# A change to a kernel

A Trainium2 kernel in raw Bass. Each change is traced through the code before it is run; then its result is given, and at the end why.

## The inputs

The reference program's inputs, by name, type and shape:

~~~text
x: float32 [32, 64, 128]
ctx_1024: float32 [32, 1601, 128]
mask_BxS2_bf1: bool [32, 1601]
L0_xattn_self_out_w: float32 [128, 128]
L0_xattn_self_out_b: float32 [128]
L0_xattn_cross_in_w: float32 [384, 128]
L0_xattn_cross_in_b: float32 [384]
L0_xattn_cross_out_w: float32 [128, 128]
L0_xattn_cross_out_b: float32 [128]
L0_xattn_ln1_g: float32 [128]
L0_xattn_ln1_b: float32 [128]
L0_xattn_ln2_g: float32 [128]
L0_xattn_ln2_b: float32 [128]
L0_xattn_ln3_g: float32 [128]
L0_xattn_ln3_b: float32 [128]
L0_xattn_ffn_w1: float32 [512, 128]
L0_xattn_ffn_b1: float32 [512]
L0_xattn_ffn_w2: float32 [128, 512]
L0_xattn_ffn_b2: float32 [128]
L0_attn_Wq: float32 [128, 128]
L0_attn_Wk: float32 [128, 128]
L0_attn_Wv: float32 [128, 128]
L0_attn_Wo: float32 [128, 128]
L0_attn_fmq_w: float32 [16, 16]
L0_attn_fmq_b: float32 [16]
L0_attn_fmk_w: float32 [16, 16]
L0_attn_fmk_b: float32 [16]
L0_attn_rms_w: float32 [16]
L0_ffn_Wr: float32 [128, 8]
L0_ffn_br: float32 [8]
L0_ffn_W1: float32 [8, 128, 192]
L0_ffn_b1: float32 [8, 192]
L0_ffn_W2: float32 [8, 192, 128]
L0_ffn_b2: float32 [8, 128]
L1_xattn_Wq: float32 [1024, 128]
L1_xattn_Wkv: float32 [2048, 128]
L1_xattn_Wout: float32 [128, 1024]
L1_xattn_b_out: float32 [128]
L1_attn_wq: float32 [128, 128]
L1_attn_bq: float32 [128]
L1_attn_wk: float32 [128, 128]
L1_attn_bk: float32 [128]
L1_attn_wv: float32 [128, 128]
L1_attn_bv: float32 [128]
L1_attn_wg: float32 [128, 128]
L1_attn_bg: float32 [128]
L1_attn_wo: float32 [128, 128]
L1_attn_bo: float32 [128]
L1_attn_wd: float32 [16, 128]
L1_attn_bd: float32 [16]
L1_attn_gamma: float32 [128]
L1_attn_beta: float32 [128]
L1_ffn_Wr: float32 [128, 8]
L1_ffn_br: float32 [8]
L1_ffn_W1: float32 [8, 128, 512]
L1_ffn_b1: float32 [8, 512]
L1_ffn_W2: float32 [8, 128, 512]
L1_ffn_b2: float32 [8, 512]
L1_ffn_W3: float32 [8, 512, 128]
L1_ffn_b3: float32 [8, 128]
~~~

## The kernel

This version passes the check below. Parts that the changes do not touch are left out, as marked.

~~~python
from contextlib import ExitStack
import numpy as np
import concourse.bass as bass
from concourse import mybir
P = 128
B, L, D = 32, 64, 128
S = 1601
PAIRS = B // 2
G = 4
GROUPS = PAIRS // G
H = 16
HD = D // H
# ... lines 13 to 15 left out
XD = 64
# ... lines 17 to 19 left out
E = 8
F0 = 512
F1 = 192
F2 = 512
U1 = E * F1 // P
FT = F2 // P
# ... lines 26 to 29 left out
GONE = -1.0e30
# ... lines 31 to 39 left out
AX = mybir.AxisListType.X
STAGES = 8
def layout(items):
    at, n = {}, 0
    for name, w in items:
        at[name] = (n, w)
# ... lines 46 to 56 left out
R_AT, R_N = layout(R_ITEMS)
# ... lines 58 to 108 left out
    t["dist"] = np.clip(np.arange(L)[None] - (p % L)[:, None], 0, None)
    return np.concatenate([np.asarray(t[n], np.float32).reshape(P, w) for n, w in C_ITEMS], 1)
# ... lines 111 to 117 stand in the diff
        c = Shared()
        c.nc, c.A, c.out = nc, A, out
        c.sem = lambda name: ctx.enter_context(nc.semaphore(name))
        sb = lambda name, shape, dt=F32: ctx.enter_context(nc.sbuf_tensor(name, shape, dt))
        c.ps = ctx.enter_context(nc.psum_tensor("banks", [P, 8, 512], F32))
# ... lines 123 to 127 left out
        c.xT = sb("xT", [P, PAIRS + 1, D])
# ... lines 129 to 131 left out
        c.one = sb("one", [P, 1])
# ... lines 133 to 137 left out
        c.ARENA = 33000
        c.arena = sb("arena", [P, c.ARENA])
        def W(name, a=0, b=None):
            s, n = W_AT[name]
            return c.w[:, s + a:s + (n if b is None else b)]
# ... lines 143 to 145 left out
        def C(name, a=0, b=None):
            s, n = C_AT[name]
            return c.c[:, s + a:s + (n if b is None else b)]
        c.W, c.R, c.C = W, R, C
# ... lines 150 to 157 stand in the diff
            sems = []
            def new_sem(name):
# ... lines 160 to 162 left out
            run_segment(c, [part(c) for part in segment], last=left == 0 or n == len(segments) - 1)
            nc.clear_and_free_semaphores(sems)
            nc.all_engine_barrier()
            if left == 0:
                break
def run_segment(c, parts, last):
# ... lines 169 to 175 stand in the diff
                fn = m.engines.get(kind)
                if fn is None:
                    continue
                for s, v in m.before:
# ... lines 180 to 182 left out
        def _(sp):
            run("sp", sp)
            if last:
                for s, v in before:
                    sp.wait_ge(s, v)
                sp.dma_start(c.out.rearrange("(i b) l d -> (b l) i d", b=2), c.x[:]).then_inc(c.stored, 16)
                sp.wait_ge(c.stored, 16)
        @block.tensor
        def _(pe):
            run("pe", pe)
        @block.vector
        def _(dve):
            run("dve", dve)
        @block.scalar
        def _(act):
            run("act", act)
        @block.gpsimd
        def _(pool):
            run("pool", pool)
class Carver:
    def __init__(self, c):
        self.c, self.at = c, 0
    def f32(self, *shape):
        n = int(np.prod(shape))
        v = self.c.arena[:, self.at:self.at + n]
        self.at += n
        assert self.at <= self.c.ARENA, self.at
        if len(shape) > 1:
            names = "abcdef"[:len(shape)]
            v = v.rearrange(f"p ({' '.join(names)}) -> p {' '.join(names)}", **dict(zip(names[1:], shape[1:])))
        return v
    def bf16(self, *shape):
        return self.two_bytes(BF16, *shape)
    def f16(self, *shape):
        return self.two_bytes(F16, *shape)
# ... lines 218 to 228 left out
def spread(ap, n, axis=2):
    if axis == 2:
        return ap.unsqueeze(2).to_broadcast([P, ap.shape[1], n])
    return ap.unsqueeze(1).to_broadcast([P, n, ap.shape[1]])
def setup(c):
    A = c.A
    m = Stage()
    constant = c.sem("constants_set")
    def sp(eng):
        eng.dma_start(c.w[:], A["weights"]).then_inc(c.loaded, 16)
        eng.dma_start(c.r[:], A["rows"]).then_inc(c.loaded, 16)
        eng.dma_start(c.c[:], A["consts"]).then_inc(c.loaded, 16)
        eng.dma_start(c.x[:], A["x"].rearrange("(i b) l d -> (b l) i d", b=2)).then_inc(c.loaded, 16)
# ... lines 242 to 247 left out
    m.engines = dict(sp=sp, pool=pool)
    m.after = [(c.loaded, 64), (constant, 5)]
# ... lines 250 to 257 left out
class Norm:
    def __init__(self, c, k, name, affine=None):
        self.c, self.affine = c, affine
        self.stats = k.f32(G, 6)
        self.mv = k.f32(G, 2)
        self.rstd = k.f32(G, 1)
        self.s_stats, self.s_mv, self.s_rstd = (c.sem(f"{name}_{n}") for n in ("stats", "mean_var", "rstd"))
        self.log = k.f32(G)
        self.s_log = c.sem(f"{name}_log")
        self.ready = c.sem(f"{name}_ready")
        if affine:
            self.s_n, self.s_g = c.sem(f"{name}_normed"), c.sem(f"{name}_scaled")
    def dve(self, eng, g, src, dst, wait=None):
# ... lines 271 to 278 left out
        last = self.s_n if self.affine else self.ready
# ... lines 280 to 296 left out
class Norms:
    def __init__(self, c, k, name):
        self.c = c
        self.stats, self.mv = k.f32(PAIRS, 6), k.f32(PAIRS, 2)
        self.var, self.rstd = k.f32(PAIRS), k.f32(PAIRS)
        self.s_stats, self.s_mv, self.s_var, self.s_rstd, self.ready = (
            c.sem(f"{name}_{n}") for n in ("stats", "mean_var", "var", "rstd", "normed"))
# ... lines 304 to 326 left out
class Turn:
    def __init__(self, c, name):
        self.c = c
        self.ps, self.ready = c.sem(f"{name}_psum"), c.sem(f"{name}_ready")
# ... lines 331 to 338 left out
class HeadMix:
    def __init__(self, c, k, name):
        self.c = c
        self.spread = k.f32(G, 2, H * L)
        self.pt = k.f32(G, 2 * 512)
        self.vals = k.f32(G, 2 * D)
        n = lambda s: c.sem(f"{name}_{s}")
        self.s_spread, self.s_vps, self.s_vals, self.s_scores = n("keys_spread"), n("values_psum"), n("values"), n("scores")
        self.s_ptps, self.s_pt, self.s_o = n("probs_turned_psum"), n("probs_turned"), n("heads_psum")
# ... lines 348 to 411 left out
def self_attention(c):
    m = Stage()
    k = Carver(c)
    N = PAIRS
    scale = D ** -0.5
# ... lines 417 to 523 left out
    def act(eng):
        def spread_keys(g):
            eng.wait_ge(s["xT"], g + 1)
            for h in range(4):
                eng.activation(keys[:, g * G:(g + 1) * G, :, h, :].rearrange("p i b q -> p (i b) q"),
                               grp(c.xT, g).rearrange("p (x q) -> p x q", q=L), ACT.Copy,
                               scale=c.C("head4")[:, h:h + 1]).then_inc(s["keys"], 1)
# ... lines 531 to 539 left out
        def all_exps(i):
# ... lines 541 to 543 left out
            eng.activation(all_e[:, i % 3, :].rearrange("p (x n) -> p x n", x=2), c.ps[:, bank:bank + 2, :], ACT.Exp,
                           scale=scale).then_inc(s["all_exps"], 1)
# ... lines 546 to 591 left out
    def dve(eng):
# ... lines 593 to 595 left out
        def held(i, h):
            bank = 2 * (i % 2)
            return c.ps[:, bank + h // 8, h % 8 * L:(h % 8 + 1) * L]
        def top(i):
            eng.wait_ge(s["all_exps"], i + 1)
            wait_if(eng, s["marked"], i - 1)
            for h in range(H):
                last = eng.max(m8[:, i % 2, h, :], held(i, h))
# ... lines 604 to 606 left out
        def mark(i):
# ... lines 608 to 610 left out
            for h in range(H):
                last = eng.match_replace(rest_e[:, i % 2, h * L:(h + 1) * L], m8[:, i % 2, h, :], held(i, h), GONE)
# ... lines 613 to 646 left out
    m.engines = dict(pe=pe, dve=dve, act=act, pool=pool)
    m.after = [(s["yT"], GROUPS)]
    return m
def cross_attention_0(c):
    m = Stage()
    scale = HD ** -0.5
# ... lines 653 to 660 left out
    qf, qt = k.f32(4, L), k.f32(4, L)
# ... lines 662 to 665 left out
    lt, unit = k.bf16(2, P), k.bf16(P)
    om, s1, rd = k.f32(4, L), k.f32(L), k.f32(L)
    sem = lambda n: c.sem(f"x0_{n}")
# ... lines 669 to 679 left out
    o_ps, o_masked, s1_made, f_ps, f_rec, f_out = (sem(f"o_{n}") for n in (
        "psum", "masked", "summed", "final_psum", "recip", "out"))
    chunks = [(0, 512), (512, 1024), (1024, 1536), (1536, S)]
    UNITS = 4
    flat = lambda a: a.rearrange("p s q -> p (s q)")
    def later(i, v, by):
        return i + (v + by) // UNITS, (v + by) % UNITS
    def unit_no(i, v):
        return i * UNITS + v
# ... lines 689 to 691 left out
    def sp(eng):
        def load_ctx(i, b):
            bb, made = i * 2 + b, i * 8 + 4 * b - 4
            wait_if(eng, v_ps, made)
            eng.dma_start(ctxT[:, b, :], c.A["ctxT"][bass.ds(bb, 1), :, :].rearrange("o d s -> (o d) s"))\
               .then_inc(ctx_loaded[b], 16)
        def spread_keys(i, b, sh):
            if sh == 0:
                eng.wait_ge(k_split, i * 8 + 4 * b + 4)
            wait_if(eng, st_ps, i * 28 + 14 * b + 7 * sh - 21)
            eng.wait_ge(k4_preset[b], 1)
            for s in (2 * sh, 2 * sh + 1):
                for t, src in ((0, kh), (1, kl), (2, kh)):
                    for rt in range(2):
                        to, at = L * rt + 2 * HD * t, L * rt + 2 * HD * s
                        eng.dma_start(k4[to:to + 2 * HD, b, s, 0:S], src[at:at + 2 * HD, 0:S])\
                           .then_inc(k4_loaded[b][sh], 16)
        load_ctx(0, 0)
        load_ctx(0, 1)
        spread_keys(0, 0, 0)
        spread_keys(0, 0, 1)
        def body(i, more):
            if more:
                load_ctx(i + 1, 0)
            spread_keys(i, 1, 0)
            spread_keys(i, 1, 1)
            if more:
                load_ctx(i + 1, 1)
                spread_keys(i + 1, 0, 0)
                spread_keys(i + 1, 0, 1)
        pairs(eng, body)
# ... lines 723 to 738 left out
            eng.tensor_tensor(flat(qt), flat(qhi), c.C("low").to_broadcast([P, 4 * L]), ALU.mult).then_inc(q_low, 1)
# ... lines 740 to 756 left out
    def pe(eng):
        held = {}
        def take_bank7(until):
            if held["until"] is not None:
                eng.wait_ge(*held["until"])
            held["until"] = until
        def keys(i, b, n):
# ... lines 764 to 767 left out
            eng.matmul(c.ps[:, 7, 0:z - a], c.W("c_wk"), ctxT[:, b, a:z], start=True, stop=True).then_inc(k_ps, 1)
        def values(i, b, n):
            take_bank7((v_made, i * 8 + 4 * b + n + 1))
            for kt in range(4 * n, min(4 * n + 4, KT)):
                w = P if kt < KT - 1 else KL
                mm = eng.matmul(c.ps[0:w, 7, (kt % 4) * P:(kt % 4 + 1) * P], ctxT[:, b, kt * P:kt * P + w],
                                c.W("c_wv"), start=True, stop=True)
            mm.then_inc(v_ps, 1)
# ... lines 776 to 782 stand in the diff
            take_bank7((q4b_made, unit_no(i, v) + 1))
            eng.wait_ge(l_made, unit_no(i, v) + 1)
            for s2 in range(2):
                o = c.ps[:, 7, s2 * P:(s2 + 1) * P]
# ... lines 787 to 797 stand in the diff
                eng.matmul(c.ps[r, 7, at:at + L], c.C(a), s1, start=True, stop=False)
                mm = eng.matmul(c.ps[r, 7, at:at + L], c.C(b), om[:, 3, :], start=False, stop=True)
            mm.then_inc(f_ps, 1)
        def maxima(i, v, a):
            b, sh = v // 2, v % 2
            n = unit_no(i, v)
            if a == 0:
                eng.wait_ge(k4_loaded[b][sh], i * NDMA + NDMA)
                eng.wait_ge(q_spread, i * 4 + 2 * b + 2)
            for rt in range(2):
                wait_if(eng, a_max, n * 14 + 2 * a + rt - 1)
                h = slice(rt * L, rt * L + L)
                if a < 6:
                    s, x = 2 * sh + a // 3, a % 3
                    mm = eng.matmul(c.ps[:, rt, :], q4a[h, b, s, :], k4[h, b, s, x * 512:(x + 1) * 512],
                                    start=True, stop=True)
                else:
                    for s2 in range(2):
                        mm = eng.matmul(c.ps[:, rt, s2 * KL:(s2 + 1) * KL], q4a[h, b, 2 * sh + s2, :],
                                        k4[h, b, 2 * sh + s2, 1536:S], start=True, stop=True)
                mm.then_inc(a_ps, 1)
# ... lines 819 to 867 left out
        maxima(0, 1, 0)
        maxima(0, 1, 1)
        scores(0, 0, 0)
        scores(0, 0, 1)
        def body(i, more):
# ... lines 873 to 904 stand in the diff
        pairs(eng, body)
        final(PAIRS - 1, UNITS - 1)
    def dve(eng):
# ... lines 908 to 914 stand in the diff
            for rt in range(2):
                eng.wait_ge(a_ps, n * 14 + 2 * a + rt + 1)
                if a < 6:
                    o = mxp[:, v % 2, a // 3, rt, a % 3:a % 3 + 1]
                    s = c.ps[:, rt, :]
                else:
                    o = mxp[:, v % 2, :, rt, 3]
                    s = c.ps[:, rt, 0:2 * KL].rearrange("p (s n) -> p s n", n=KL)
                eng.tensor_reduce(o, s, AX, ALU.max).then_inc(a_max, 1)
        def spread_max(i, v):
            n = unit_no(i, v)
            eng.wait_ge(a_max, n * 14 + 14)
            eng.tensor_reduce(mx, mxp[:, v % 2].rearrange("p s r x -> p (s r) x"), AX, ALU.max).then_inc(mx_made, 1)
# ... lines 928 to 930 left out
            eng.tensor_tensor(mxs[:, :, 1], mx, mxs[:, :, 0], ALU.subtract).then_inc(mx_low, 1)
# ... lines 932 to 934 left out
            eng.tensor_tensor(o, c.C("shift").rearrange("p (h d) -> p h d", h=2).unsqueeze(1).to_broadcast([P, 4, 2, HD]),
                              mxs.unsqueeze(3).to_broadcast([P, 4, 2, HD]), ALU.mult).then_inc(l_made, 1)
# ... lines 937 to 943 left out
            eng.tensor_tensor(om[:].rearrange("p h q -> p (h q)"), c.ps[:, 6, 0:4 * L], c.C("diag"),
                              ALU.mult).then_inc(o_masked, 1)
            eng.wait_ge(o_masked, n + 1)
            eng.tensor_reduce(s1, om[:, 0:3, :].rearrange("p h q -> p q h"), AX, ALU.add).then_inc(s1_made, 1)
        def final(i, v):
            n = unit_no(i, v)
            b, r = v // 2, slice(v % 2 * L, v % 2 * L + L)
            eng.wait_ge(f_ps, n + 1)
            eng.reciprocal(rd[r, :], c.ps[r, 7, L:2 * L]).then_inc(f_rec, 1)
            eng.wait_ge(f_rec, n + 1)
            eng.tensor_tensor(c.o[r, i, b * L:(b + 1) * L], c.ps[r, 7, 0:L], rd[r, :], ALU.mult).then_inc(f_out, 1)
        eng.tensor_copy(unit, c.C("ident")).then_inc(unit_made, 1)
        eng.memset(lt.rearrange("p s n -> p (s n)"), 0.0).then_inc(l_zero, 1)
        for b in range(2):
            eng.tensor_copy(k4[:, b].rearrange("p s n -> p (s n)"), c.C("ones").to_broadcast([P, 4 * (S + 1)]))\
# ... lines 959 to 967 left out
        def body(i, more):
            for v in range(UNITS):
                here = lambda by: more or v + by < UNITS
                old = i + v > 0
                for st in range(STEPS):
                    if st == 0 and old:
                        mask_mix(*later(i, v, -1))
                    if st < 5:
                        if here(1):
# ... lines 977 to 991 stand in the diff
    def act(eng):
        def keys(i, b, n):
# ... lines 994 to 996 left out
            eng.activation(kf[:, a:z], c.ps[:, 7, 0:z - a], ACT.Identity, bias=c.W("c_bk")).then_inc(k_copied, 1)
        def values(i, b, n):
# ... lines 999 to 1004 left out
            eng.activation(o, s, ACT.Copy).then_inc(v_made, 1)
        def exps(i, v, st):
# ... lines 1007 to 1010 left out
            eng.activation(pr[0:w, at % 4, :].rearrange("p (x n) -> p x n", x=2)[:, :, 0:n], c.ps[0:w, bank:bank + 2, 0:n],
                           ACT.Exp, scale=scale).then_inc(p_made, 1)
# ... lines 1013 to 1018 left out
        def body(i, more):
            for v in range(UNITS):
# ... lines 1021 to 1028 stand in the diff
                        elif more:
                            keys(i + 1, v // 2, n)
        pairs(eng, body)
    m.engines = dict(sp=sp, pool=pool, pe=pe, dve=dve, act=act)
    m.after = [(f_out, PAIRS * UNITS)]
# ... lines 1034 to 1165 left out
    m.engines = dict(pe=pe, dve=dve, act=act, pool=pool)
    m.after = [(s["x_ready"], GROUPS)]
    return m
def linear_attention(c):
    m = Stage()
    k = Carver(c)
    N = PAIRS
# ... lines 1173 to 1180 left out
    at = k.f32(2, 4, G * 2 * L)
# ... lines 1182 to 1258 left out
    def act(eng):
# ... lines 1260 to 1269 left out
        for g in range(GROUPS):
            eng.wait_ge(s["q_psum"], g + 1)
            for f in range(2):
                for h in range(2):
                    eng.activation(qs[:, g, f, :, h, :], cols(c.ps[:, 5, :]), ACT.Exp, scale=1.0 - 2.0 * f,
                                   bias=off[:, f, h:h + 1]).then_inc(s["q_made"], 1)
# ... lines 1276 to 1279 left out
        eng.activation(lg, ss, ACT.Ln, scale=1.0 / LD, bias=c.eps[:, 0:1]).then_inc(s["logs"], 1)
        eng.wait_ge(s["logs"], 1)
        eng.activation(rr, lg, ACT.Exp, scale=-0.5).then_inc(s["rstd"], 1)
# ... lines 1283 to 1287 left out
    def dve(eng):
        one = lambda n: c.W(n).to_broadcast([P, 2])
# ... lines 1290 to 1304 left out
        def squares(g):
# ... lines 1306 to 1311 left out
            eng.tensor_reduce(ss[:, g * G * LH:(g + 1) * G * LH], by_head(sq), AX, ALU.add).then_inc(s["sums"], 1)
# ... lines 1313 to 1319 left out
        for g in range(GROUPS):
            o = grp(on, g)
            eng.tensor_tensor(by_head(o), by_head(o), spread(rr[:, g * G * LH:(g + 1) * G * LH], LD), ALU.mult)\
               .then_inc(s["scaled"], 1)
            eng.wait_ge(s["scaled"], g + 1)
            o = o.rearrange("p (i d) -> p i d", d=D)
            eng.tensor_tensor(o, o, c.R("rms").unsqueeze(1).to_broadcast([P, G, D]), ALU.mult).then_inc(s["weighted"], 1)
# ... lines 1327 to 1329 left out
    m.engines = dict(pe=pe, dve=dve, act=act, pool=pool)
    m.after = [(s["x_ready"], GROUPS)]
    return m
def mixture(c, layer):
    m = Stage()
    nm = f"m{layer}"
# ... lines 1336 to 1346 stand in the diff
    xn = k.f32(N, D)
    stats, mv, var, rstd = k.f32(N, 6), k.f32(N, 2), k.f32(N), k.f32(N)
    lg, ex, sm, rs = k.f32(N, E), k.f32(N, E), k.f32(N), k.f32(N)
    NS = 6
    pr, rest, m8 = k.f32(N, E + NS), k.f32(N, E + NS), k.f32(N, 8)
    comb, combT = k.f32(N, E), k.f32(P)
    NH = 4
    hT = k.f32(NH, G * P)
    gate = k.f32(2, G * P) if layer == 2 else None
# ... lines 1356 to 1358 left out
    s = {n: c.sem(f"{nm}_{n}") for n in names}
    if layer == 1:
# ... lines 1361 to 1363 left out
    A = c.A
    last_use = {u: e for e in range(E) for u, _ in need(e)}
# ... lines 1366 to 1377 stand in the diff
                eng.wait_ge(s["normed"], i + 1)
                mm = eng.transpose(c.ps[:, g, j * P:(j + 1) * P], xn[:, i, :], c.C("ident"))
# ... lines 1380 to 1386 left out
        eng.wait_ge(s["w_loaded"], 16 * nw)
        def hidden(g, u):
            n = g * units + u
            w = slice(u * P, (u + 1) * P)
            wait_if(eng, s["hidden"], n - 1)
            if layer == 1:
# ... lines 1393 to 1400 stand in the diff
            eng.wait_ge(s["hidden"], g * units + need(e)[-1][0] + 1)
            for j in range(G):
                for x, (u, wo) in enumerate(need(e)):
                    mm = eng.matmul(c.ps[:, 4 + e % 2, j * P:(j + 1) * P], hT[:, (g * units + u) % NH, j * P:(j + 1) * P],
                                    w3[:, wo * D:(wo + 1) * D], start=x == 0, stop=x == len(need(e)) - 1)
            mm.then_inc(s["out_psum"], 1)
# ... lines 1407 to 1412 stand in the diff
                eng.wait_ge(s["bias_added"], g)
            r = slice(g * G * E, (g + 1) * G * E)
            eng.matmul(c.ps[:, 6, :], combT[r, :], bo[r, :], start=True, stop=True).then_inc(s["bias_psum"], 1)
# ... lines 1416 to 1450 left out
    def free_hidden(eng, n):
        v = n - NH
        if v >= 0:
            eng.wait_ge(s["out_psum"], v // units * E + last_use[v % units] + 1)
    def act(eng):
# ... lines 1456 to 1461 stand in the diff
            eng.wait_ge(s["combT_psum"], 1)
            eng.activation(combT, c.ps[:, 7, 0:P], ACT.Copy).then_inc(s["combT"], 1)
        def fold(f):
# ... lines 1465 to 1467 left out
            eng.activation(dst[:, 4 * t:4 * t + 4, :].rearrange("p (x h) d -> p h x d", h=2),
                           c.ps[:, 2:4, 0:2 * D].rearrange("p h (x d) -> p h x d", x=2), ACT.Copy).then_inc(q["folded"], 1)
        def turn_queries(g):
            eng.wait_ge(q["turned_psum"], g + 1)
            eng.activation(xT(g), c.ps[:, 2 + g % 2, :], ACT.Copy).then_inc(q["xT"], 1)
        folds = {(need(e)[-1][0] + 3): e for e in range(E)}
        for n in range(GROUPS * units):
# ... lines 1475 to 1477 left out
            if layer == 1 and n >= units and n % units == units - 1 and n // units > 0:
                turn_queries(n // units - 1)
            if n == need(1)[-1][0] + 2:
                weights()
            eng.wait_ge(s["hidden_psum"], n + 1)
            if layer == 1:
                free_hidden(eng, n)
# ... lines 1485 to 1501 stand in the diff
            eng.bn_stats(stats[:, i, :], c.x[:, i, :]).then_inc(s["stats"], 1)
        for i in range(N):
# ... lines 1504 to 1513 stand in the diff
        eng.wait_ge(s["biased"], 1)
        if layer == 2:
            eng.tensor_copy(pr[:, :, 0:E], lg).then_inc(s["probs"], 1)
        eng.tensor_reduce(sm, lg, AX, ALU.max).then_inc(s["max"], 1)
        eng.wait_ge(s["max"], 1)
        eng.tensor_tensor(lg, lg, spread(sm, E), ALU.subtract).then_inc(s["shifted"], 1)
        eng.wait_ge(s["exps"], 1)
        if layer == 1:
            eng.tensor_reduce(rs, ex, AX, ALU.add).then_inc(s["sums"], 1)
            eng.wait_ge(s["sums"], 1)
            eng.reciprocal(sm, rs).then_inc(s["recips"], 1)
            eng.wait_ge(s["recips"], 1)
            eng.tensor_tensor(pr[:, :, 0:E], ex, spread(sm, E), ALU.mult).then_inc(s["probs"], 1)
# ... lines 1527 to 1529 left out
        for i in range(N):
            last = eng.max(m8[:, i, :], pr[:, i, :])
        last.then_inc(s["top8"], 1)
        eng.wait_ge(s["top8"], 1)
        settle(c, eng)
        for i in range(N):
            last = eng.match_replace(rest[:, i, :], m8[:, i, :], pr[:, i, :], GONE)
        last.then_inc(s["marked"], 1)
        eng.wait_ge(s["marked"], 1)
        if layer == 1:
            eng.scalar_tensor_tensor(out=comb, in0=rest[:, :, 0:E], scalar=GONE / 2, in1=pr[:, :, 0:E], op0=ALU.is_le,
                                     op1=ALU.mult).then_inc(s["comb"], 1)
        else:
            eng.scalar_tensor_tensor(out=ex, in0=rest[:, :, 0:E], scalar=GONE / 2, in1=ex, op0=ALU.is_le,
                                     op1=ALU.mult).then_inc(s["chosen"], 1)
            eng.wait_ge(s["chosen"], 1)
            eng.tensor_reduce(rs, ex, AX, ALU.add).then_inc(s["sums"], 1)
            eng.wait_ge(s["sums"], 1)
# ... lines 1548 to 1553 stand in the diff
            eng.wait_ge(s["out_psum"], n + 1)
            wait_if(eng, s["out_added"], n)
            if e == 2:
                eng.wait_ge(s["bias_added"], g + 1)
# ... lines 1558 to 1564 stand in the diff
                eng.wait_ge(s["bias_psum"], g + 1)
                eng.wait_ge(s["out_added"], n + 1)
                x = c.x[:, g * G:(g + 1) * G, :].rearrange("p i d -> p (i d)")
                eng.tensor_tensor(x, c.ps[:, 6, :], x, ALU.add).then_inc(s["bias_added"], 1)
        def measure(g):
            eng.wait_ge(s["out_added"], g * E + E)
            q_norms.dve_measure(eng, g, lambda i: c.x[:, i, :])
        for g in range(GROUPS):
            for e in range(E):
                if layer == 2:
                    for f in range(FT):
                        n = g * units + e * FT + f
                        if f == 2 and n > 2:
                            results((n - FT) // units, e - 1 if e else E - 1)
# ... lines 1579 to 1585 stand in the diff
                    if g > 0 and e == 2:
                        measure(g - 1)
# ... lines 1588 to 1590 left out
        if layer == 1:
            measure(GROUPS - 1)
            q_norms.dve_apply(eng, GROUPS - 1, lambda i: c.x[:, i, :], lambda i: xn[:, i, :])
# ... lines 1594 to 1599 stand in the diff
    return mixture(c, 1)
def cross_attention_1(c):
    m = Stage()
    scale = XD ** -0.5
# ... lines 1604 to 1609 left out
    qf = c.y[:].rearrange("p (b i) d -> p b (i d)", b=2)
# ... lines 1611 to 1617 left out
    peak, per_peak, unit = k.f32(1), k.f32(1), k.f32(2, 1)
    ones, diag, row = k.f32(P), k.f32(P), k.f32(P)
# ... lines 1620 to 1625 left out
    sem = lambda n: c.sem(f"x1_{n}")
# ... lines 1627 to 1630 left out
    peaked, floored, inverse, units, diag_made = (sem(n) for n in ("ctx_peak", "peak_floored", "peak_inverse", "ctx_unit",
# ... lines 1632 to 1640 left out
    f_ps, out_made = sem("out_psum"), sem("out_made")
# ... lines 1642 to 1647 left out
    def sp(eng):
        n = (KT - 1) * P
        eng.wait_ge(padded, 1)
        for bt in range(B):
            b = bt % 2
            if bt > 0:
                eng.wait_ge(ctx_split, bt)
                eng.wait_ge(peaked, bt)
            eng.dma_start(ctxT, c.A["ctxT"][bt]).then_inc(ctxT_loaded, 16)
            wait_if(eng, hidden, bt - 1)
            eng.dma_start(mrow8[:, b, 0:S], c.A["mask"][bt:bt + 1, :].to_broadcast([P, S])).then_inc(mask_loaded[b], 16)
            wait_if(eng, n_split, bt)
            eng.dma_start(ctxn[:, 0:KT - 1, :], c.A["ctx"][bt, 0:n, :].rearrange("(t p) d -> p t d", p=P)).then_inc(ctx_loaded, 16)
            eng.dma_start(ctxn[0:KL, KT - 1, :], c.A["ctx"][bt, n:S, :]).then_inc(ctx_loaded, 16)
    def pool(eng):
        one = lambda *n: (c.one[:] if len(n) == 1 else c.one[:].unsqueeze(2)).to_broadcast([P, *n])
# ... lines 1664 to 1687 left out
    def pe(eng):
# ... lines 1689 to 1731 left out
        def queries(i, x):
            take_bank6((q_made, i * 4 + x + 1))
            for h in range(4):
                mm = eng.matmul(c.ps[:, 6, h * P:(h + 1) * P], c.fold[:, 4 * x + h, :], c.xT[:, i, :], start=True, stop=True)
            mm.then_inc(q_ps, 1)
# ... lines 1737 to 1749 left out
        def final(bt):
            b = bt % 2
            take_bank6((out_made, bt + 1))
            mm = eng.matmul(c.ps[b * L:(b + 1) * L, 6, 0:D], c.C("stack"), acc[:, b, :], start=True, stop=True)
            mm.then_inc(f_ps, 1)
# ... lines 1755 to 1785 left out
        p, at = g // 2, g % 2 * P
# ... lines 1787 to 1793 left out
    def dve(eng):
        def low(g, gr):
# ... lines 1796 to 1799 left out
        def maxima(g, half):
            a, z = halves[half]
            eng.wait_ge(scored[half], g + 1)
            if half == 0:
                wait_if(eng, t_ps, 4 * (g - 3))
                if g % T == 0:
                    eng.wait_ge(hidden, g // T + 1)
            src = c.ps[:, 2 * half:2 * half + 2, :].rearrange("p x n -> p (x n)")[:, 0:z - a]
            settle(c, eng)
            eng.tensor_tensor_reduce(out=sm[:, g % 4, a:z], in0=src, in1=hide[:, g // T % 2, a:z], scale=1.0,
                                     scalar=-BIG, op0=ALU.add, op1=ALU.max,
                                     accum_out=mx[:, g % 4, half:half + 1]).then_inc(taken[half], 1)
            if half == 1:
                eng.wait_ge(taken[0], g + 1)
                eng.wait_ge(taken[1], g + 1)
                eng.tensor_scalar(nmx[:, g % 4, :], mx[:, g % 4, 0:1], mx[:, g % 4, 1:2], -scale, ALU.max,
                                  ALU.mult).then_inc(shift, 1)
        def peaks(bt):
# ... lines 1818 to 1828 left out
            eng.tensor_scalar(diag, c.C("ident"), per_peak, TOP, ALU.mult, ALU.mult).then_inc(diag_made, 1)
        def project(t):
# ... lines 1831 to 1837 left out
            if hp == 0:
                eng.wait_ge(bias_ready, 1)
                wait_if(eng, f_ps, bt - 1)
                before = first_acc
            else:
                eng.wait_ge(y_added, t)
                before = acc[:, b, :]
            eng.scalar_tensor_tensor(out=acc[:, b, :], in0=c.ps[:, 6, t % 2 * P:t % 2 * P + D], scalar=r, in1=before, op0=ALU.mult,
                                     op1=ALU.add).then_inc(y_added, 1)
        def final(bt):
            b = bt % 2
            x = c.x[b * L:(b + 1) * L, bt // 2, :]
            eng.wait_ge(f_ps, bt + 1)
            eng.tensor_tensor(x, c.ps[b * L:(b + 1) * L, 6, 0:D], x, ALU.add).then_inc(out_made, 1)
# ... lines 1852 to 1876 left out
    def act(eng):
        def high(g, gr):
# ... lines 1879 to 1893 left out
        def queries(i, x):
            eng.wait_ge(q_ps, i * 4 + x + 1)
            wait_if(eng, q_split, i * 2)
            o = qf.rearrange("p b (h q) -> p h b q", q=L)[:, 4 * x:4 * x + 4]
            eng.activation(o, c.ps[:, 6, :].rearrange("p (h b q) -> p h b q", b=2, q=L), ACT.Copy).then_inc(q_made, 1)
# ... lines 1899 to 1907 left out
        for g in range(TILES + LATE):
# ... lines 1909 to 1918 left out
            if g < TILES:
                high(g, 2)
                high(g, 3)
            if g + AHEAD < TILES:
                exp(g + AHEAD)
    m.engines = dict(sp=sp, pool=pool, pe=pe, dve=dve, act=act)
    m.after = [(out_made, B)]
    return m
# ... lines 1927 to 1932 stand in the diff
    norms = Norms(c, k, "ra_pre")
# ... lines 1934 to 1954 left out
    at, _ = R_AT["a_bg"]
# ... lines 1956 to 2098 left out
    def act(eng):
# ... lines 2100 to 2103 left out
        def spread_keys(g):
            eng.wait_ge(s["rotated"], g + 1)
            for h in range(4):
                eng.activation(keys[:, g * G:(g + 1) * G, :, h, :].rearrange("p i b q -> p (i b) q"),
                               kT[:, g % 2, :].rearrange("p (x q) -> p x q", q=L), ACT.Copy,
                               scale=c.C("head4")[:, h:h + 1]).then_inc(s["keys"], 1)
# ... lines 2110 to 2132 left out
        eng.activation(flat, flat, ACT.Identity, bias=c.one[:, 0:1]).then_inc(s["decay_e1"], 1)
# ... lines 2134 to 2136 left out
        eng.activation(flat, flat, ACT.Exp, scale=-8.0 * LN2, bias=c.dec[:, 0:1]).then_inc(s["decay_x"], 1)
        eng.wait_ge(s["decay_x"], 1)
        eng.activation(flat, flat, ACT.Ln, scale=-1.0, bias=c.one[:, 0:1]).then_inc(s["decay"], 1)
# ... lines 2140 to 2182 left out
    def dve(eng):
# ... lines 2184 to 2228 left out
        def centre(g):
            eng.wait_ge(s["mu_psum"], g + 1)
            o = by_head(grp(on, g))
            eng.tensor_tensor(o, o, spread(c.ps[:, 7, 0:G * H], HD), ALU.subtract).then_inc(s["centred"], 1)
# ... lines 2233 to 2236 left out
            eng.tensor_reduce(rs[:, 1, :], by_head(sq), AX, ALU.add).then_inc(s["sqsum"], 1)
        def scale(g):
# ... lines 2239 to 2241 left out
            eng.tensor_tensor(by_head(o), by_head(o), spread(rstd, HD), ALU.mult).then_inc(s["normed"], 1)
# ... lines 2243 to 2247 left out
            eng.wait_ge(s["gate"], g + 1)
            eng.tensor_tensor(o, o, grp(gate, g), ALU.mult).then_inc(s["gated"], 1)
# ... lines 2250 to 2252 left out
        for t in range(LAST + 1):
            if 2 <= t < N + 2:
# ... lines 2255 to 2260 stand in the diff
                if t == 4 * g + 7:
                    centre(g)
                if t == 4 * g + 9:
# ... lines 2264 to 2271 stand in the diff
_INS = ["x", "ctxT", "ctx", "mask", "weights", "rows", "consts", "m1w1", "m1w2", "m1bo", "m2w1", "m2w2", "m2w3", "m2bo", "xw"]
def kernel(**inputs):
# ... lines 2274 to 2313 left out
    w = dict(self_out=v["L0_xattn_self_out_w"].T, c_wq=wq, c_wk=ciw[D + kq].T, c_wv=ciw[2 * D:].T,
# ... lines 2315 to 2319 left out
             m2_b2=rows_of(v["L1_ffn_b2"].reshape(-1, 1)),
             a_wq=v["L1_attn_wq"], a_wqT=v["L1_attn_wq"].T, a_wk=v["L1_attn_wk"], a_wkT=v["L1_attn_wk"].T,
             a_wv=v["L1_attn_wv"].T, a_wg=v["L1_attn_wg"].T, a_wo=v["L1_attn_wo"].T, a_wd=v["L1_attn_wd"].T,
             c_bq=bq, c_bk=col(cib[D + kq]), c_bv=col(cib[2 * D:]), ffn_b1=rows_of(v["L0_xattn_ffn_b1"].reshape(-1, 1)),
# ... lines 2324 to 2333 left out
    a = dict(
# ... lines 2335 to 2341 left out
        m2w1=v["L1_ffn_W1"].transpose(1, 0, 2).reshape(P, E * F2), m2w2=v["L1_ffn_W2"].transpose(1, 0, 2).reshape(P, E * F2),
        m2w3=rows_of(v["L1_ffn_W3"].reshape(E * F2, D)),
# ... lines 2344 to 2356 left out
~~~

## The check

Each version is built for the chip and then run in the instruction-level simulator with its race detector on. The run must end, and the outputs must be finite and agree with the reference within bounds. A version can fail by a data race, a semaphore race, a deadlock, NaN or inf, wrong values, a read of memory that it has not written, or a refusal by the build. The simulator fills memory that was never written with NaN and refuses most reads of bytes that still belong to an earlier tile. The race detector takes semaphore waits and drains, with what follows from them, as order. Queue order serves between TensorE's matmuls and transposes, except in the row-tile case below; on another engine it does not order a compute instruction's write after an earlier compute instruction's read, whatever the distance. It also counts as data races, when nothing orders them, two engines on one PSUM bank and 32-partition quadrant, reads included; two matmuls from different row tiles of one tiling mode into one bank and quadrant; and two Pool instructions in which different Q7 cores both read or both write the same 16 partitions, the cores being counted from each operand's start partition. A wait on an engine's compute instruction covers its earlier compute instructions. Most reads of SBUF or PSUM bytes last written under another tensor's name are refused, padding included.

## Change 1, to the kernel above

~~~diff
--- before.py
+++ after.py
@@ -111,7 +111,7 @@
 class Shared:
     pass
 class Stage:
-    pass
+    beside = False
 def build(nc, A, out, stages=STAGES):
     ctx = ExitStack()
     with ctx:
@@ -150,8 +150,8 @@
         c.loaded = ctx.enter_context(nc.semaphore("inputs_loaded"))
         c.stored = ctx.enter_context(nc.semaphore("output_stored"))
         segments = [[setup, self_attention, cross_attention_0, feed_forward, linear_attention],
-                    [mixture_0], [cross_attention_1], [rotary_attention, mixture_1]]
-        left = stages + 1
+                    [mixture_0], [cross_attention_1], [rotary_attention, weights_2, mixture_1]]
+        left = stages + 2
         for n, segment in enumerate(segments):
             segment = segment[:left]
             left -= len(segment)
@@ -169,7 +169,10 @@
     nc = c.nc
     before = []
     for m in parts:
-        m.before, before = before, m.after
+        if m.beside:
+            m.before, before = [], before + m.after
+        else:
+            m.before, before = before, m.after
     with nc.Block() as block:
         def run(kind, eng):
             for m in parts:
@@ -776,7 +779,7 @@
         def queries(i, b):
             take_bank7((q_made, i * 2 + b + 1))
             for s in range(4):
-                mm = eng.matmul(c.ps[:, 7, 2 * P + s * L:2 * P + (s + 1) * L], c.W("c_wq", s * P, (s + 1) * P),
+                mm = eng.matmul(c.ps[:, 7, s * L:(s + 1) * L], c.W("c_wq", s * P, (s + 1) * P),
                                 c.xT[:, i, b * L:(b + 1) * L], start=True, stop=True)
             mm.then_inc(q_ps, 1)
         def shifts(i, v):
@@ -787,11 +790,8 @@
                 eng.matmul(o, lt[:, s2, :], unit, start=True, stop=False)
                 mm = eng.matmul(o, unit, q4a[:, v // 2, 2 * (v % 2) + s2, :], start=False, stop=True)
             mm.then_inc(m_ps, 1)
-        def final(i, v, alone=True):
-            if alone:
-                take_bank7((f_out, unit_no(i, v) + 1))
-            else:
-                held["until"] = (f_out, unit_no(i, v) + 1)
+        def final(i, v):
+            take_bank7((f_out, unit_no(i, v) + 1))
             eng.wait_ge(s1_made, unit_no(i, v) + 1)
             r = slice(v % 2 * L, v % 2 * L + L)
             for at, a, b in ((0, "num_a", "num_b"), (L, "den_a", "den_b")):
@@ -873,32 +873,29 @@
             for v in range(UNITS):
                 b = v // 2
                 here = lambda by: more or v + by < UNITS
-                asks = v % 2 == 1 and more
                 for st in range(STEPS):
                     if st < 5:
                         if here(1):
                             maxima(*later(i, v, 1), st + 2)
-                    elif st == 5 and here(2):
-                        maxima(*later(i, v, 2), 0)
-                    if st == 2:
-                        if asks:
-                            queries(i + 1, v // 2)
-                        if i + v > 0:
-                            final(*later(i, v, -1), alone=not asks)
-                    elif st < 5:
-                        n = st - (st > 2)
+                    elif here(2):
+                        maxima(*later(i, v, 2), st - 5)
+                    if st < 4:
+                        n = st
                         if v % 2 == 0:
                             if here(2):
                                 values(*((i, 1) if v == 0 else (i + 1, 0)), n)
                         elif more:
                             keys(i + 1, v // 2, n)
+                    elif st == 4:
+                        if i + v > 0:
+                            final(*later(i, v, -1))
+                    elif st == 6 and v % 2 == 1 and more:
+                        queries(i + 1, v // 2)
                     mix(i, v, st)
                     if st < 5:
                         scores(i, v, st + 2)
                     if st == 5 and here(1):
                         shifts(*later(i, v, 1))
-                    if st == 6 and here(2):
-                        maxima(*later(i, v, 2), 1)
                 if here(1):
                     scores(*later(i, v, 1), 0)
                     scores(*later(i, v, 1), 1)
@@ -908,7 +905,7 @@
         def queries(i, b):
             eng.wait_ge(q_ps, i * 2 + b + 1)
             wait_if(eng, q_spread, i * 4 + 2 * b)
-            eng.tensor_tensor(qf, c.ps[:, 7, 2 * P:2 * P + 4 * L].rearrange("p (s q) -> p s q", q=L), spread(c.W("c_bq"), L),
+            eng.tensor_tensor(qf, c.ps[:, 7, 0:4 * L].rearrange("p (s q) -> p s q", q=L), spread(c.W("c_bq"), L),
                               ALU.add).then_inc(q_made, 1)
         def maxima(i, v, a):
             n = unit_no(i, v)
@@ -977,15 +974,14 @@
                             maxima(*later(i, v, 1), st + 2)
                     elif here(2):
                         maxima(*later(i, v, 2), st - 5)
-                    if st == 2 and v % 2 == 1 and more:
-                        eng.wait_ge(f_ps, unit_no(i, v))
-                        queries(i + 1, v // 2)
-                    if st == 2 and old:
-                        final(*later(i, v, -1))
                     if st == 4 and here(1):
                         spread_max(*later(i, v, 1))
+                    if st == 4 and old:
+                        final(*later(i, v, -1))
                     if st == 5 and here(1):
                         add_shift(*later(i, v, 1))
+                    if st == 6 and v % 2 == 1 and more:
+                        queries(i + 1, v // 2)
         pairs(eng, body)
         mask_mix(PAIRS - 1, UNITS - 1)
         final(PAIRS - 1, UNITS - 1)
@@ -1021,8 +1017,8 @@
                 here = lambda by: more or v + by < UNITS
                 for st in range(STEPS):
                     exps(i, v, st)
-                    if st in (1, 2, 4, 5):
-                        n = st - 1 - (st > 3)
+                    if 1 <= st < 5:
+                        n = st - 1
                         if v % 2 == 0:
                             if here(2):
                                 values(*((i, 1) if v == 0 else (i + 1, 0)), n)
@@ -1336,11 +1332,20 @@
     k = Carver(c)
     N = PAIRS
     if layer == 1:
-        w1, w2, w3 = k.f32(E * F1), None, k.f32(2 * E * D)
+        w1, w3 = k.f32(E * F1), k.f32(2 * E * D)
         units, bias, router, row = U1, "m1_b1", "r1", "br1"
         need = lambda e: [(3 * e // 2, 2 * e), (3 * e // 2 + 1, 2 * e + 1)]
     else:
-        w1, w2, w3 = k.f32(E * F2), k.f32(E * F2), k.f32(E * FT * D)
+        w12 = c.w12
+        wh, wl, w3 = k.f16(2, E, F2), k.f16(2, E, F2), k.f32(E * FT * D)
+        xh, xl = k.f16(N * D), k.f16(N * D)
+        ones, diag, top, peak_col = k.f32(P), k.f32(2 * E), k.f32(1), k.f32(1)
+        peak, per_peak, unit, per_unit = (k.f32(2, E) for _ in range(4))
+        b2, comb2 = k.f32(E, FT), k.f32(N, E)
+        t = {n: c.sem(f"{nm}_{n}") for n in ("ones", "peaks_turned", "peak", "floored", "peak_diag", "peak_psum", "peak_spread",
+                                             "per_peak", "scale", "unit", "per_unit", "b2", "scaled", "high", "split", "x_high",
+                                             "x_low", "comb2")}
+        XTOP, WTOP = 1024.0, 16384.0
         units, bias, router, row = E * FT, "m2_b1", "r2", "br2"
         need = lambda e: [(e * FT + f, e * FT + f) for f in range(FT)]
     bo = k.f32(G * D)
@@ -1366,12 +1371,18 @@
     xT = lambda g: c.xT[:, g * G:(g + 1) * G, :].rearrange("p i d -> p (i d)")
     def sp(eng):
         for w, name in (((w1, "m1w1"), (w3, "m1w2"), (bo, "m1bo")) if layer == 1 else
-                        ((w1, "m2w1"), (w2, "m2w2"), (w3, "m2w3"), (bo, "m2bo"))):
+                        ((w3, "m2w3"), (bo, "m2bo"))):
             eng.dma_start(w, A[name]).then_inc(s["w_loaded"], 16)
         if layer == 1:
             eng.dma_start(xw.rearrange("p a n -> p (a n)"), A["xw"]).then_inc(q["w_loaded"], 16)
-    nw = 3 if layer == 1 else 4
+    nw = 3 if layer == 1 else 2
     def pe(eng):
+        if layer == 2:
+            eng.wait_ge(w12.peaked, 2 * E)
+            eng.transpose(c.ps[0:2 * E, 7, 0:P], w12.peaks, c.C("ident")).then_inc(t["peaks_turned"], 1)
+            eng.wait_ge(t["ones"], 1)
+            eng.wait_ge(t["peak_diag"], 1)
+            eng.matmul(c.ps[:, 7, P:P + 2 * E], ones[0:2 * E, :], diag[0:2 * E, :], start=True, stop=True).then_inc(t["peak_psum"], 1)
         for g in range(GROUPS):
             for j in range(G):
                 i = g * G + j
@@ -1393,8 +1404,19 @@
                 eng.matmul(c.ps[:, n % 2, :], w1[:, w], xT(g), start=True, stop=True).then_inc(s["hidden_psum"], 1)
             else:
                 bk = 2 * (n % 2)
-                eng.matmul(c.ps[:, bk, :], w1[:, w], xT(g), start=True, stop=True)
-                eng.matmul(c.ps[:, bk + 1, :], w2[:, w], xT(g), start=True, stop=True).then_inc(s["hidden_psum"], 1)
+                e, f = u // FT, slice(u % FT * P, (u % FT + 1) * P)
+                at = slice(g * G * P, (g + 1) * G * P)
+                if n == 0:
+                    eng.wait_ge(t["x_high"], GROUPS)
+                    eng.wait_ge(t["x_low"], GROUPS)
+                if g == 0 and u % FT == 0:
+                    eng.wait_ge(t["split"], e + 1)
+                for x in range(2):
+                    o = c.ps[:, bk + x, :]
+                    eng.matmul(o, wh[:, x, e, f], xh[:, at], start=True, stop=False)
+                    eng.matmul(o, wh[:, x, e, f], xl[:, at], start=False, stop=False)
+                    mm = eng.matmul(o, wl[:, x, e, f], xh[:, at], start=False, stop=True)
+                mm.then_inc(s["hidden_psum"], 1)
         def results(g, e):
             n = g * E + e
             wait_if(eng, s["out_added"], n - 1)
@@ -1407,6 +1429,8 @@
         def biases(g):
             if g == 0:
                 eng.wait_ge(s["comb"], 1)
+                if layer == 2:
+                    eng.wait_ge(t["peak_spread"], 1)
                 eng.transpose(c.ps[:, 7, 0:P], comb.rearrange("p i e -> p (i e)"), c.C("ident")).then_inc(s["combT_psum"], 1)
                 eng.wait_ge(s["combT"], 1)
             else:
@@ -1456,6 +1480,9 @@
         for g in range(GROUPS):
             eng.wait_ge(s["turned_psum"], g + 1)
             eng.activation(xT(g), c.ps[:, g, :], ACT.Copy).then_inc(s["xT"], 1)
+        if layer == 2:
+            for g in range(GROUPS):
+                eng.activation(xh[:, g * G * P:(g + 1) * G * P], c.ps[:, g, :], ACT.Copy, scale=XTOP).then_inc(t["x_high"], 1)
         eng.wait_ge(s["shifted"], 1)
         eng.activation(ex.rearrange("p i e -> p (i e)"), lg.rearrange("p i e -> p (i e)"), ACT.Exp).then_inc(s["exps"], 1)
         def weights():
@@ -1485,17 +1512,31 @@
                 eng.activation(hT[:, n % NH, :], c.ps[:, n % 2, :], ACT.Gelu, bias=c.W(bias, u, u + 1)).then_inc(s["hidden"], 1)
             else:
                 wait_if(eng, s["hidden"], n - 1)
-                eng.activation(gate[:, n % 2, :], c.ps[:, 2 * (n % 2), :], ACT.Silu,
-                               bias=c.W(bias, u, u + 1)).then_inc(s["gate"], 1)
+                if n == 0:
+                    eng.wait_ge(t["unit"], 1)
+                eng.activation(gate[:, n % 2, :], c.ps[:, 2 * (n % 2), :], ACT.Silu, bias=c.W(bias, u, u + 1),
+                               scale=unit[:, 0, u // FT:u // FT + 1]).then_inc(s["gate"], 1)
         if layer == 1:
             turn_queries(GROUPS - 1)
     def pool(eng):
+        if layer == 2:
+            eng.memset(ones, 1.0).then_inc(t["ones"], 1)
         eng.wait_ge(s["mean_var"], N)
         eng.tensor_tensor(var, mv[:, :, 1], c.eps[:].to_broadcast([P, N]), ALU.add).then_inc(s["var"], 1)
         eng.wait_ge(s["var"], 1)
         eng.tensor_tensor(rstd, var, c.power[:].to_broadcast([P, N]), ALU.pow).then_inc(s["rstd"], 1)
         if layer == 1:
             q_norms.pool(eng)
+        else:
+            one = c.one[:].unsqueeze(2).to_broadcast([P, 2, F2])
+            eng.wait_ge(t["scale"], 1)
+            for e in range(E):
+                w = w12.raw[:, :, e, :]
+                eng.tensor_tensor(w, w, spread(per_peak[:, :, e], F2), ALU.mult).then_inc(t["scaled"], 1)
+                eng.wait_ge(t["scaled"], e + 1)
+                eng.tensor_tensor(wh[:, :, e, :], w, one, ALU.mult).then_inc(t["high"], 1)
+                eng.wait_ge(t["high"], e + 1)
+                eng.tensor_tensor(wl[:, :, e, :], w, wh[:, :, e, :], ALU.subtract).then_inc(t["split"], 1)
     def dve(eng):
         eng.memset(pr[:, :, E:E + NS], BIG).then_inc(s["sentinels"], 1)
         for i in range(N):
@@ -1504,10 +1545,32 @@
             eng.wait_ge(s["stats"], i + 1)
             settle(c, eng)
             eng.bn_aggr(mv[:, i, :], stats[:, i, :]).then_inc(s["mean_var"], 1)
+        if layer == 2:
+            eng.wait_ge(t["peaks_turned"], 1)
+            eng.tensor_reduce(top[0:2 * E, :], c.ps[0:2 * E, 7, 0:P], AX, ALU.max).then_inc(t["peak"], 1)
+            eng.wait_ge(t["peak"], 1)
+            eng.tensor_scalar(peak_col[0:2 * E, :], top[0:2 * E, :], 1e-25, None, ALU.max).then_inc(t["floored"], 1)
+            eng.wait_ge(t["floored"], 1)
+            eng.tensor_scalar(diag[0:2 * E, :], c.C("ident")[0:2 * E, 0:2 * E], peak_col[0:2 * E, :], None,
+                              ALU.mult).then_inc(t["peak_diag"], 1)
         eng.wait_ge(s["rstd"], 1)
         for i in range(N):
             eng.tensor_scalar(xn[:, i, :], c.x[:, i, :], mv[:, i, 0:1], rstd[:, i:i + 1], ALU.subtract,
                               ALU.mult).then_inc(s["normed"], 1)
+            if layer == 2 and i == 0:
+                eng.wait_ge(t["peak_psum"], 1)
+                eng.tensor_copy(peak, c.ps[:, 7, P:P + 2 * E].rearrange("p (w e) -> p w e", w=2)).then_inc(t["peak_spread"], 1)
+                eng.wait_ge(t["peak_spread"], 1)
+                eng.reciprocal(per_unit, peak).then_inc(t["per_peak"], 1)
+                eng.wait_ge(t["per_peak"], 1)
+                eng.tensor_scalar(per_peak, per_unit, WTOP, None, ALU.mult).then_inc(t["scale"], 1)
+                eng.tensor_scalar(unit, peak, 1 / (WTOP * XTOP), None, ALU.mult).then_inc(t["unit"], 1)
+        if layer == 2:
+            for g in range(GROUPS):
+                eng.wait_ge(t["x_high"], g + 1)
+                at = slice(g * G * P, (g + 1) * G * P)
+                eng.scalar_tensor_tensor(out=xl[:, at], in0=c.ps[:, g, :], scalar=XTOP, in1=xh[:, at], op0=ALU.mult,
+                                         op1=ALU.subtract).then_inc(t["x_low"], 1)
         eng.wait_ge(s["logits"], 1)
         eng.tensor_tensor(lg, c.ps[:, 6, 0:N * E].rearrange("p (i e) -> p i e", e=E),
                           c.R(row).unsqueeze(1).to_broadcast([P, N, E]), ALU.add).then_inc(s["biased"], 1)
@@ -1548,6 +1611,14 @@
             eng.reciprocal(sm, rs).then_inc(s["recips"], 1)
             eng.wait_ge(s["recips"], 1)
             eng.tensor_tensor(comb, ex, spread(sm, E), ALU.mult).then_inc(s["comb"], 1)
+            eng.wait_ge(s["comb"], 1)
+            eng.wait_ge(t["unit"], 1)
+            eng.tensor_tensor(comb2, comb, unit[:, 1, :].unsqueeze(1).to_broadcast([P, N, E]), ALU.mult).then_inc(t["comb2"], 1)
+            eng.wait_ge(t["scale"], 1)
+            eng.scalar_tensor_tensor(out=b2, in0=c.W("m2_b2").rearrange("p (e f) -> p e f", e=E), scalar=XTOP,
+                                     in1=spread(per_peak[:, 1, :], FT), op0=ALU.mult, op1=ALU.mult).then_inc(t["b2"], 1)
+            eng.wait_ge(t["b2"], 1)
+            eng.wait_ge(t["comb2"], 1)
         eng.wait_ge(s["comb"], 1)
         def results(g, e):
             n = g * E + e
@@ -1558,7 +1629,7 @@
             for j in range(G):
                 i = g * G + j
                 x = c.x[:, i, :]
-                last = eng.scalar_tensor_tensor(out=x, in0=c.ps[:, 4 + e % 2, j * P:(j + 1) * P], scalar=comb[:, i, e:e + 1],
+                last = eng.scalar_tensor_tensor(out=x, in0=c.ps[:, 4 + e % 2, j * P:(j + 1) * P], scalar=(comb if layer == 1 else comb2)[:, i, e:e + 1],
                                                 in1=x, op0=ALU.mult, op1=ALU.add)
             last.then_inc(s["out_added"], 1)
             if e == 1:
@@ -1579,7 +1650,7 @@
                         eng.wait_ge(s["gate"], n + 1)
                         free_hidden(eng, n)
                         eng.scalar_tensor_tensor(out=hT[:, n % NH, :], in0=c.ps[:, 2 * (n % 2) + 1, :],
-                                                 scalar=c.W("m2_b2", n % units, n % units + 1), in1=gate[:, n % 2, :],
+                                                 scalar=b2[:, e, f:f + 1], in1=gate[:, n % 2, :],
                                                  op0=ALU.add, op1=ALU.mult).then_inc(s["hidden"], 1)
                 else:
                     results(g, e)
@@ -1594,6 +1665,8 @@
         if layer == 2:
             results(GROUPS - 1, E - 1)
     m.engines = dict(sp=sp, pe=pe, dve=dve, act=act, pool=pool)
+    if layer == 2:
+        assert k.at <= w12.low
     m.after = [(s["out_added"], GROUPS * E), (s["bias_added"], GROUPS)] + ([(q["xT"], GROUPS)] if layer == 1 else [])
     return m
 def mixture_0(c):
@@ -1927,6 +2000,7 @@
 def rotary_attention(c):
     m = Stage()
     k = Carver(c)
+    c.w12 = Weights2(c)
     N = PAIRS
     xn, qT, gate, on = c.fold, c.foldv, c.y, c.o
     wqr, wkr, br = k.f32(D), k.f32(D), k.f32(2)
@@ -2255,6 +2329,7 @@
                 divide(t - 2)
             if t < N:
                 shift(t)
+                c.w12.dve_peak(eng, t)
             for g in range(GROUPS):
                 if t == 4 * g + 5:
                     sums(g)
@@ -2264,8 +2339,30 @@
                     scale(g)
                 if t == 4 * g + 14:
                     add(g)
+    assert k.at <= c.w12.low
     m.engines = dict(pe=pe, dve=dve, act=act, pool=pool)
     m.after = [(s["x_ready"], GROUPS)]
+    return m
+class Weights2:
+    def __init__(self, c):
+        top = c.ARENA - 2 * E * F2
+        self.low = top - 2 * E
+        self.raw = c.arena[:, top:].rearrange("p (w e f) -> p w e f", w=2, e=E)
+        self.peaks = c.arena[:, self.low:top]
+        self.loaded, self.peaked = c.sem("w12_loaded"), c.sem("w12_peaks")
+    def dve_peak(self, eng, n):
+        w, e = n // E, n % E
+        eng.wait_ge(self.loaded, 32)
+        eng.tensor_reduce(self.peaks[:, n:n + 1], self.raw[:, w, e, :], AX, ALU.max,
+                          apply_absolute_value=True).then_inc(self.peaked, 1)
+def weights_2(c):
+    m = Stage()
+    m.beside = True
+    def sp(eng):
+        for w, name in ((0, "m2w1"), (1, "m2w2")):
+            eng.dma_start(c.w12.raw[:, w].rearrange("p e f -> p (e f)"), c.A[name]).then_inc(c.w12.loaded, 16)
+    m.engines = dict(sp=sp)
+    m.after = []
     return m
 def mixture_1(c):
     return mixture(c, 2)
~~~

### Trace

1. Hunks in order.
- `Stage.beside = False`.
- `build`: `weights_2` joins the last segment, and `left = stages + 2`.
- `run_segment`: a `beside` part gets `before = []` and adds its `after`.
- x0 `pe`: queries move to bank 7 columns 0:256. `final` always takes the bank. The steps become values/keys 0..3, final 4, shifts 5, queries 6, and maxima(later 2) at 5 and 6.
- x0 `dve`: the query read is moved, and final at 4 and queries at 6 follow suit.
- x0 `act`: values/keys at steps 1..4.
- Mixture layer 2: f16 `wh`, `wl`, `xh`, `xl`; peaks through bank 7; scales `unit`, `per_peak`; `b2`, `comb2`; `nw = 2`.
- Rotary: `Weights2` at the arena's top, and `dve_peak` for 16 trips.

2. Stage counting. The segments hold 5 + 1 + 1 + 3 = 10 parts, and `stages + 2 = 10`. The rotary part is built first, so `c.w12` exists before `weights_2` and `mixture_1` use it. `mixture_1.before` becomes rotary's `x_ready` plus an empty list. The ordering is unchanged for it.

3. Bank 7 in x0. Is any evacuation unwaited? Every user now calls `take_bank7`. The chain for v=1 is keys 0..3 (released by ACT's copies), final (`f_out`), shifts (`q4b_made`), queries (`q_made`, i*2+b+1), then values at the next v. The removed `eng.wait_ge(f_ps, unit_no(i, v))` kept DVE's query read away from the final's matmuls. Now the next PE user waits `q_made`, and queries wait for the shift's evacuation, so no overlap is left.

4. Can the new order form a cycle? PE step k issues keys(k) and waits for the copy of keys(k-1), which ACT does at its step k after exps(k). exps(k) needs scores(k), issued at PE step k-2 or in the previous unit. For PE step 4, final waits copy 3, which ACT does at step 4 after exps(4); scores(4) went out at step 2. It also waits `s1_made`, made by DVE's `mask_mix` at step 0.

5. DVE step 4 is maxima(later 1, 6), `spread_max`, final. PE step 4 issues maxima(...,6) before final. PE step 5 issues maxima(later 2, 0), mix(5), then shifts, which waits `f_out` and `l_made`, both from DVE step 4. DVE step 5 takes maxima 0 and then `add_shift`. The producer of `q4b_made` stands in omitted lines. ACT's printed body has no such call and Pool cannot read PSUM, so `add_shift` is the place consistent with what is printed.

6. PE step 6: maxima(later 2, 1) has rt=0 waiting `a_max` n*14+1 and rt=1 waiting n*14+2, both given by DVE's maxima 0. Then queries waits the shift. DVE step 6 runs maxima 1 and then queries, the same order as PE. The last unit has `more` false, so there are no queries, and the trailing `final` pairs with DVE's.

7. Do later queries starve a reader? queries(i+1,0) comes at (i,1) step 6, and `q_spread` is needed by maxima(i+1,0,0) at (i,2) step 5. For b=1 the request is at (i,3) step 6 and the need at (i+1,0) step 5. Both precede. The Pool loop is left out. Even if it treats queries before the key splits, PE's four key chunks wait on no split of their own batch, and chunks 1 to 3 wait on ACT copies into disjoint columns of `kf`. The split is needed no earlier than the next unit's step 5.

8. `om` and `s1` are rewritten at the next step 0. DVE's final at step 4 waited `f_ps` of the PE reads first, which settles it.

9. Arena. top = 33000 - 8192 = 24808, and low = 24792. Mixture 2: `wh`, `wl`, `w3` 12288; `xh`, `xl` 2048; ones..peak_col 146; four (2,E) 64; `b2`, `comb2` 160; `bo` 512; `xn` 2048; stats group 160; `lg`..`rs` 288; `pr`, `rest`, `m8` 576; comb pair 256; `hT` 2048; gate 1024. Sum 21618 words, below 24792 by 3174 words (12.4 KiB). Rotary's total cannot be formed; its assert depends on unprinted lines.

10. Early load. SP writes raw at the segment's start, after `all_engine_barrier`, and DVE waits `self.loaded` 32, the full count of two DMAs. Peaks: 16 reduces cover w = n//8, e = n%8, and PE waits `peaked` 16. Pool's in-place scaling waits `scale`, which follows PE's wait through peak_psum, so the reduces are finished.

11. Peak chain. The transpose [128,16] goes to ps[0:16,7,0:128]. DVE reduces, floors and builds `diag`, each with a wait. PE waits `peak_diag` before writing the same bank. `ones` [16,128] against diag [16,16] gives [128,16], each column one peak. Pool memsets `ones` before its `mean_var` wait, and DVE reaches `peak_diag` before waiting `rstd`, so there is no cycle. Does the combT transpose meet DVE's copy from bank 7? `biases` waits `peak_spread`, which closes that.

12. x split. ACT reads bank g; DVE reads it only after `x_high` g+1, when ACT is on another bank. PE's first hidden write waits `x_high` 4 and `x_low` 4. A normed value is at most about 11.3, times 1024 gives 11600; weights reach 16384. Both are finite in f16.

13. Pool split. `scaled`, `high` and `split` each have their wait at e+1. All operands start at partition 0 and none touches PSUM. PE waits `split` e+1 on the first unit of each expert in g=0, and later groups reuse it.

14. Algebra. The gate's scale peak/(WTOP·XTOP) undoes the first product. `b2` = bias·XTOP·WTOP/peak matches the second product's scale, and `comb2` = comb·unit removes it after the third matmul. The output bias uses unscaled `comb`. The three-term product drops only low×low. `start` and `stop` bracket each bank separately, and bank reuse keeps the `hidden` n-1 wait.

15. Write-after-read on one engine: the new DVE and ACT buffers are each written once. Pool's in-place write has its own later readers waited. `unit`, `b2` and `comb2` reads are preceded by `t["unit"]`, `t["b2"]` and `t["comb2"]` waits.

16. Weighing. No printed line leads to a failure. What remains is rotary's unseen arena total and omitted names or Pool order. The riskiest new access is DVE reading `raw` while rotary runs; `eng.wait_ge(self.loaded, 32)` closes it, with `assert k.at <= c.w12.low` guarding space. The forecast is a pass.

Verdict before the run: it passes the check (chance of passing: 80 in 100).

### Result

The version passed the check. It also gave the right result on a Trainium2 chip.

## Why change 1 passed

A near version failed with a data race:

~~~text
PsumBankConflict: PSUM bank conflict (core 0): PE WRITE(banks) and the earlier Activation READ(banks) both use PSUM bank 1, partitions 0-31, and nothing orders them: the earlier instruction is Activation instruction #2536 and engine PE is only synchronized with Activation instructions through #2535.
Prior Instruction I-54357 : ACT Activation out=[dt.float16@arena_set+25088:[[66000, 128], [1, 512]]] in=[dt.float32@banks_set+512:[[4096, 128], [1, 512]], 0, 1024, 0] func=ActivationFunctionType.Copy  update:S[m2_x_high]++1
[cut]
~~~

From that version to this one:

~~~diff
--- before.py
+++ after.py
@@ -1407,7 +1407,7 @@
                 e, f = u // FT, slice(u % FT * P, (u % FT + 1) * P)
                 at = slice(g * G * P, (g + 1) * G * P)
-                if u == 0:
-                    eng.wait_ge(t["x_high"], g + 1)
-                    eng.wait_ge(t["x_low"], g + 1)
+                if n == 0:
+                    eng.wait_ge(t["x_high"], GROUPS)
+                    eng.wait_ge(t["x_low"], GROUPS)
                 if g == 0 and u % FT == 0:
                     eng.wait_ge(t["split"], e + 1)
~~~

The riskiest place is the first hidden unit of layer 2. Banks 0 to 3 of `c.ps` still hold the turned activations. ACT reads `c.ps[:, g, :]` a second time for `xh`, and DVE reads it again for `xl`. PE at n = 0 has `bk = 2 * (n % 2)` = 0, so it writes banks 0 and 1; n = 1 writes banks 2 and 3.

This version waits at n = 0 for `x_high` and `x_low` at `GROUPS` = 4, so all eight reads have finished before the first write.

The near version waited at `u == 0` for g + 1, which is 1 at the first unit. That released bank 0 only. The message shows it: ACT's read at `banks_set+512` is bank 1, its update is `m2_x_high`, and PE is ordered only through #2535, while that read is #2536. The wait counted activation groups, but the write covers banks chosen by n.

The rule, that two engines on one PSUM bank and quadrant need an order, is in the message. The Trainium skill's PSUM page also states it for the chip, where a collision raises an error and can return wrong data. The near version on a chip: not run. This version passed the simulator and, separately, gave the right result on a chip.

The trace in hindsight. The forecast was right. Step 12 decided it: it notes that the first hidden write waits `x_high` 4 and `x_low` 4, though it does not spell out that n = 0 already covers bank 1. Step 16 put the greatest risk elsewhere, on DVE's read of `raw`. The 21618 words of step 9 and the margin of 3174 recount correctly for the printed buffers. Step 5 placed `q4b_made` in `add_shift` by inference, and steps 3, 5 and 7 lean partly on left-out lines of the keys, shift and Pool code. The pass settles the doubts about rotary's arena total and about a cycle there.

To carry over. When a change adds late readers of PSUM banks that another loop will reuse, list the banks the first write touches and check that its wait covers the readers of all of them, not just the group whose data it needs.
